# A change to a kernel

A Trainium2 kernel in raw Bass. Each change is traced through the code before it is run; then its result is given, and at the end why.

## The inputs

The reference program's inputs, by name, type and shape:

~~~text
L0_attn_x: float32 [4, 512, 256]
L0_attn_wq_codes: float32 [256, 2048]
L0_attn_wq_scales: float32 [8, 2048]
L0_attn_bq: float32 [2048]
L0_attn_wk_codes: float32 [256, 2048]
L0_attn_wk_scales: float32 [8, 2048]
L0_attn_bk: float32 [2048]
L0_attn_wv_codes: float32 [256, 2048]
L0_attn_wv_scales: float32 [8, 2048]
L0_attn_bv: float32 [2048]
L0_attn_wo_codes: float32 [2048, 256]
L0_attn_wo_scales: float32 [64, 256]
L0_attn_bo: float32 [256]
L0_ffn_W: float32 [256, 256]
L0_ffn_gate_w: float32 [8, 256]
L0_ffn_A: float32 [8, 16, 256]
L0_ffn_B: float32 [8, 256, 16]
L0_c: float32 [4, 256]
L0_wmod: float32 [256, 1536]
~~~

## The kernel

This version passes the check below. Parts that the changes do not touch are left out, as marked.

~~~python
import concourse.bass as bass
from concourse import mybir
from contextlib import ExitStack
def kernel_body(
    nc: bass.Bass,
    x: bass.AP,
    wq_codes: bass.AP,
    wq_scales: bass.AP,
    bq: bass.AP,
    wk_codes: bass.AP,
    wk_scales: bass.AP,
    bk: bass.AP,
    wv_codes: bass.AP,
    wv_scales: bass.AP,
    bv: bass.AP,
    wo_codes: bass.AP,
    wo_scales: bass.AP,
    bo: bass.AP,
    ffn_w: bass.AP,
    gate_w: bass.AP,
    lora_a: bass.AP,
    lora_b: bass.AP,
# ... lines 23 to 25 left out
):
    f32 = mybir.dt.float32
    f32r = mybir.dt.float32r
    ALU = mybir.AluOpType
    ACT = mybir.ActivationFunctionType
    AX = mybir.AxisListType
    B, S, D = x.shape
    FEAT = wq_codes.shape[1]
    HD = 128
    P = 128
    PAIRS = FEAT // (2 * HD)
    PW = 2 * HD
    DC = D // P
    QT = S // P
    BLK = D // wq_scales.shape[0]
    NB = P // BLK
    SPB = 2
    SPP = SPB * B
    EXP, RANK = lora_a.shape[0], lora_a.shape[1]
    ER = EXP * RANK
    O = ffn_w.shape[0]
    LORA_ALPHA = 16.0
    EPS = 1e-5
    MODS = wmod.shape[1] // P
    SA, CA, GA, SB, CB, GB = (DC * i for i in range(6))
    NT = B * QT
    SCORE_SCALE = float(HD) ** -0.5
    assert D == 256 and S == 512 and ER == P and B == 4
    with ExitStack() as ctx:
        def sb(name, shape, dt=f32):
            return ctx.enter_context(nc.sbuf_tensor(name, shape, dt))
        def sem(name):
            return ctx.enter_context(nc.semaphore(name))
        ident = sb("ident", [P, P])
        x_nat = sb("x_nat", [P, NT, D])
        hT_hi = sb("hT_hi", [P, DC, B * S], f32r)
        hT_lo = sb("hT_lo", [P, DC, B * S], f32r)
        hT32 = sb("hT32", [P, 2, S])
# ... lines 64 to 66 left out
        w_hi = {m: sb(f"w{m}_hi", [P, 2, PW], f32r) for m in "qkvo"}
        w_lo = {m: sb(f"w{m}_lo", [P, 2, PW], f32r) for m in "qkvo"}
        stage = sb("stage", [P, 8, 2 * PW])
        def staged(i):
            return {m: stage[:, i + 2 * "qkvo".index(m)].rearrange("p (c n) -> p c n", c=2) for m in "qkvo"}
        codes, scales = staged(0), staged(1)
        w32 = scales
# ... lines 74 to 79 left out
        G = P // 32
# ... lines 81 to 94 left out
        NH = FEAT // P
        VECS = 3 * NH
# ... lines 97 to 103 left out
        modT = sb("modT", [P, MODS, B])
# ... lines 105 to 112 left out
        ones = sb("ones", [P, 1, 1])
        one = ones[:, 0]
# ... lines 115 to 136 left out
        GROUPS = ((0, 1, 2), (3,))
        GT = 3 * QT
# ... lines 139 to 144 left out
        wmat = scratch[:, 5 * GT * EXP:5 * GT * EXP + NT * EXP].rearrange("p (t e) -> p t e", e=EXP)
        def bank(name):
            return ctx.enter_context(nc.psum_tensor(name, [P, S], f32))
        score_ps = [bank(f"score{i}") for i in range(QT)]
        qv_ps, ky_ps = bank("qv"), bank("ky")
        o_ps = [bank("o"), bank("y")]
        y_ps = [o_ps[1], score_ps[3]]
        y_end = [score_ps[2], o_ps[0]]
        end_ps = [*score_ps[0:3], qv_ps]
        f_banks = [*score_ps[0:2], *y_ps, score_ps[2], score_ps[0], o_ps[0], ky_ps]
        ident_0, ident_ok, iota_ok, half_ok = (sem(n) for n in ("ident_0", "ident_ok", "iota_ok", "half_ok"))
        ld_c, c_tr, ld_vec, vec_tr, vec_ok, ld_wmod, ld_wmod2, ld_ffn = (
            sem(n) for n in ("ld_c", "c_tr", "ld_vec", "vec_tr", "vec_ok", "ld_wmod", "ld_wmod2", "ld_ffn"))
        ld_x_first, ld_x1_first, ld_b = sem("ld_x_first"), sem("ld_x1_first"), sem("ld_b")
        ld_x = [sem(f"ld_x{b}") for b in range(B)]
        ld_w = {m: sem(f"ld_w{m}") for m in "qkvo"}
        ld_w_first = {m: sem(f"ld_w{m}_first") for m in "qkvo"}
        ld_rows = {m: sem(f"ld_rows_{m}") for m in "qkv"}
        h0_hi, h1_hi, shift0_ok, z_act_ok = sem("h0_hi"), sem("h1_hi"), sem("shift0_ok"), sem("z_act_ok")
        half_mm, half_hi, half_lo = ({m: sem(f"{m}_half_{n}") for m in "qk"} for n in ("mm", "hi", "lo"))
        rows_zero, block_zero = sem("rows_zero"), sem("block_zero")
        block_ok, rows_mm = sem("block_ok"), {m: sem(f"rows_{m}_mm") for m in "qkv"}
        c_exped, silu_step, mod_mm, mod_ok = (sem(n) for n in ("c_exped", "silu_step", "mod_mm", "mod_ok"))
        mod2_mm, guard_step, guard_ok, gate_tr, gate_ev, gate_kept, ld_ga, ld_gb = (
            sem(n) for n in ("mod2_mm", "guard_step", "guard_ok", "gate_tr", "gate_ev", "gate_kept", "ld_ga", "ld_gb"))
        bo_mm, bo_ok, bv_zero, ld_bo, bv_ok, ga_bo_ok = (sem(n) for n in ("bo_mm", "bo_ok", "bv_zero", "ld_bo", "bv_ok", "ga_bo_ok"))
        zb_ok, shift_ok, zin_ok, hb_hi = sem("zb_ok"), sem("shift_ok"), sem("zin_ok"), sem("hb_hi")
        end_tr, end_hi_ok, p_lo_dve = sem("end_tr"), sem("end_hi_ok"), sem("p_lo_dve")
        dense_mm, neg_ok = sem("dense_mm"), sem("neg_ok")
        xb_ok = [sem(f"xb_ok{b}") for b in range(B)]
        silu_ok = sem("silu_ok")
        bias_ok = sem("bias_ok")
        ffn_tr, ffn_ev = sem("ffn_tr"), sem("ffn_ev")
        ln_step, ln_var, ln_rstd, z_ok = (sem(n) for n in ("ln_step", "ln_var", "ln_rstd", "z_ok"))
        h_tr, h_ev, h_hi, h_lo = (sem(n) for n in ("h_tr", "h_ev", "h_hi", "h_lo"))
        w_prod = {m: sem(f"w{m}_prod") for m in "qkvo"}
        wq_scaled = sem("wq_scaled")
        w_hi_ok = {m: sem(f"w{m}_hi_ok") for m in "qkvo"}
# ... lines 183 to 196 left out
        gate_dram = nc.dram_tensor("gate_rows", (B, 2, D), f32, kind="Internal").ap()
        mod_cols = wmod.rearrange("(c p) n -> p c n", p=P)
        CODES = dict(q=wq_codes, k=wk_codes, v=wv_codes, o=wo_codes)
        SCALES = dict(q=wq_scales, k=wk_scales, v=wv_scales, o=wo_scales)
        LDW = 16 * 3
        LDW_FIRST = 16 * 5
        INPUT_AT = {1: 2, 3: 3}
        INPUT_BANKS = {0: score_ps[2:4], 1: o_ps, 2: o_ps, 3: (o_ps[0], ky_ps)}
        def batch_of(s):
            return (s % SPP) // SPB
        def tokens(b):
            return slice(b * S, (b + 1) * S)
        def ag_view(b, u):
            return (qv_ps if b else y_ps[0], ky_ps)[u][:, 0:2 * (ER + EXP)].rearrange("p (t n) -> p t n", t=2)
        def v_view(bank):
            return bank[:, :].rearrange("p (t f) -> p t f", t=2)
        def hwT_bank(b):
            return qv_ps
        MOVED = 16 * G * G
        def landed(p, s):
            return MOVED * (SPP // 2) * p + MOVED * (s // 2 + 1)
        def flat(v):
            return v.rearrange("p i k q -> p (i k q)")
        def turned(par, kt):
            return pT32[:, par, :, :, kt, :].rearrange("p a i q -> p i a q")
        def load_weights(queue, m, p):
# ... lines 223 to 230 left out
            cols = CODES[m].rearrange("(c p) f -> p c f", p=P)
            queue.dma_start(codes[m][:, :, :], cols[:, :, bass.ds(PW * p, PW)]).then_inc(ld_w[m], 16)
            for c in range(DC):
                start = PW * p + c * NB * FEAT
                src = bass.AP(SCALES[m].tensor, start, [[FEAT, NB], [0, BLK], [1, PW]])
                queue.dma_start(scales[m][:, c], src).then_inc(ld_w[m], 16)
        def load_first(queue, m):
            if m == "o":
                rows = CODES[m].rearrange("(h p) d -> p h d", p=P)[:, 0:2]
            else:
                rows = CODES[m].rearrange("(c p) f -> p c f", p=P)[:, :, 0:PW]
            queue.dma_start(codes[m][:, :, :], rows).then_inc(ld_w_first[m], 16)
            if m == "o":
                for a in range(NB):
                    src = bass.AP(SCALES[m].tensor, a * D, [[0, BLK], [NB * D, 2], [1, PW]])
                    queue.dma_start(scales[m][BLK * a:BLK * (a + 1)], src).then_inc(ld_w_first[m], 16)
        def load_rows(queue, m):
            src = bass.AP(SCALES[m].tensor, 0, [[FEAT, NB], [NB * FEAT, 2], [1, PW]])
            queue.wait_ge(rows_zero, 1 + "kqv".index(m))
            queue.dma_start(scale_rows[m][0:NB], src).then_inc(ld_rows[m], 16)
        def first_scales(m):
            return {"q": o_ps[0], "k": o_ps[1], "v": score_ps[1]}[m][:, :].rearrange("p (c n) -> p c n", c=2)
        mod_banks = (ky_ps, qv_ps)
        half_banks = dict(q=(qv_ps, o_ps[0]), k=(ky_ps, o_ps[1]))
        def half_tokens(u):
            return slice(u * S // 2, (u + 1) * S // 2)
        def split(t, kt):
            return t[:, kt].rearrange("p (i a q) -> p i a q", i=QT, a=G)
# ... lines 259 to 266 left out
            def load_x(b):
                sp.dma_start(x_nat[:, b * QT:(b + 1) * QT], x[b].rearrange("(p t) d -> p t d", p=P)).then_inc(ld_x[b], 16)
# ... lines 269 to 278 left out
            def pair(p, first=False, last=False):
                for s in range(SPP - 1 if last else SPP):
                    n = SPP * p + s
                    par = s % 2
                    sp.wait_ge(pB_ok, QT * (n + 1))
                    for a in range(G):
                        for g in range(G):
                            sp.dma_start(flat(pT32[32 * g:32 * (g + 1), par, a]),
                                         flat(pB[32 * a:32 * (a + 1), par, g])).then_inc(p_land[par], 16)
# ... lines 288 to 297 left out
        def _(pool):
# ... lines 299 to 303 left out
            pool.memset(minus_half[:, :], -0.5).then_inc(half_ok, 1)
            pool.memset(ones[:, :, :], 1.0).then_inc(half_ok, 1)
            pool.memset(minus_one[:, :], -1.0).then_inc(half_ok, 1)
            for e in range(EXP):
                pool.memset(iota8[:, :, e:e + 1], float(e)).then_inc(iota_ok, 1)
            pool.wait_ge(half_ok, 3)
            def inverse_std(i):
                pool.wait_ge(ln_var, i + 1)
                if 0 < i < 2 * B - 1:
                    pool.tensor_tensor(mv[:, i % B, :, 0], mv[:, i % B, :, 0], minus_one[:, :].to_broadcast([P, QT]),
                                       ALU.mult).then_inc(neg_ok, 1)
                pool.tensor_tensor(rstd[:, i % B], var_eps[:, i % B], minus_half[:, :].to_broadcast([P, QT]),
                                   ALU.pow).then_inc(ln_rstd, 1)
                if 0 < i < 2 * B - 1:
                    pool.wait_ge(ln_rstd, i + 1)
                    pool.wait_ge(neg_ok, i)
                    pool.tensor_tensor(shift[:, i % B], rstd[:, i % B], mv[:, i % B, :, 0], ALU.mult).then_inc(shift_ok, 1)
            def product(m, p):
                if isinstance(p, int) and p == 0:
                    pool.wait_ge(ld_w_first[m], LDW_FIRST)
                else:
                    pool.wait_ge(ld_w[m], LDW * p)
                if m == "q":
                    pool.wait_ge(wq_scaled, p)
                pool.tensor_tensor(w32[m][:, :, :], codes[m][:, :, :], scales[m][:, :, :], ALU.mult).then_inc(w_prod[m], 1)
            def parts(m, p, j):
                if m == "v":
                    cut, done = (slice(None), slice(None), slice(None)), p
                elif m == "o":
                    cut, done = (slice(None), j, slice(None)), 2 * p + j
                else:
                    cut, done = (slice(None), slice(None), slice(j * HD, (j + 1) * HD)), 2 * p + j
                pool.wait_ge(w_prod[m], p + 1)
                pool.tensor_tensor(w_hi[m][cut], w32[m][cut], one[:, 0:1].to_broadcast([P, PW]) if m == "o" else ones[:, 0:1].to_broadcast([P, 2, HD if m in "qk" else PW]), ALU.mult).then_inc(w_hi_ok[m], 1)
                pool.wait_ge(w_hi_ok[m], done + 1)
                pool.tensor_tensor(w_lo[m][cut], w32[m][cut], w_hi[m][cut].bitcast(f32), ALU.subtract).then_inc(w_ok[m], 1)
            def input_lo(b):
                for c in range(DC):
                    if b == 1 and c == 0:
                        pool.wait_ge(h_hi, 2)
                    elif b == 1:
                        pool.wait_ge(h1_hi, 1)
                    else:
                        pool.wait_ge(hb_hi, DC * (b - 2) + c + 1)
                    pool.tensor_tensor(hT_lo[:, c, tokens(b)], hT32[:, c], hT_hi[:, c, tokens(b)].bitcast(f32),
                                       ALU.subtract).then_inc(h_lo, 1)
            def prob_low(n, par, kts=range(QT)):
                for kt in kts:
                    pool.wait_ge(p_hi_ok, QT * n + kt + 1)
                    pool.tensor_tensor(split(pT_lo, kt), turned(par, kt), split(pT_hi, kt).bitcast(f32),
                                       ALU.subtract).then_inc(p_lo_ok, 1)
            inverse_std(0)
            parts("k", 0, 0)
            parts("q", 0, 0)
            parts("q", 0, 1)
            inverse_std(1)
            parts("v", 0, 0)
            parts("k", 0, 1)
            def gate(b):
                pool.wait_ge(y_ok, QT * (SPP * (PAIRS - 1) + SPB * (b + 1)))
                pool.wait_ge(ld_ga, 16)
                pool.tensor_tensor(y_acc[:, b * QT:(b + 1) * QT], y_acc[:, b * QT:(b + 1) * QT],
                                   ga_row[:, b:b + 1].to_broadcast([P, QT, D]), ALU.mult).then_inc(yg_ok[b], 1)
            def add_gated_bo(b):
                pool.wait_ge(ld_ga, 16)
                pool.wait_ge(bo_ok, 1)
                if b >= 2:
                    pool.wait_ge(xb_ok[b - 2], 1)
                pool.tensor_tensor(ga_bo[:, b % 2], ga_row[:, b], bo_row[:, :], ALU.mult).then_inc(ga_bo_ok, 1)
                pool.wait_ge(ga_bo_ok, b + 1)
                pool.tensor_tensor(x_nat[:, b * QT:(b + 1) * QT], x_nat[:, b * QT:(b + 1) * QT],
                                   ga_bo[:, b % 2:b % 2 + 1].to_broadcast([P, QT, D]), ALU.add).then_inc(xb_ok[b], 1)
            def times_gb(b):
                pool.wait_ge(ffn_ev, 2)
                pool.wait_ge(ld_gb, 16)
                pool.tensor_tensor(w_gb[b], wT[:, :, :], gb_row[:, b:b + 1].to_broadcast([P, DC, O]), ALU.mult).then_inc(wg_ok[b], 1)
                pool.tensor_tensor(b_gb[b], bT[:, :], gb_row[:, b], ALU.mult).then_inc(wg_ok[b], 1)
            def pair(p, first=False, last=False):
                for s in range(SPP):
# ... lines 383 to 393 left out
                    elif not last:
# ... lines 395 to 402 left out
                        elif s > 5:
                            if s == 7:
                                pool.wait_ge(w_hi_ok["v"], p + 2)
                                pool.tensor_tensor(w_lo["v"][:, :, :], w32["v"][:, :, :], w_hi["v"][:, :, :].bitcast(f32),
                                                   ALU.subtract).then_inc(w_ok["v"], 1)
# ... lines 408 to 440 left out
            N = SPP * PAIRS
            def weighted_rows(b):
                g = (0, 0, 0, 1)[b]
                pool.wait_ge(wmat_ok, g + 1)
                rows = lora[b].rearrange("p t (e r) -> p (t e) r", e=EXP)
                weights = wmat[:, b * QT:(b + 1) * QT].rearrange("p t e -> p (t e)")
                pool.tensor_tensor(rows, rows, weights.unsqueeze(2).to_broadcast([P, QT * EXP, RANK]), ALU.mult).then_inc(hw_ok, 1)
            inverse_std(B + 1)
            gate(2)
            pool.wait_ge(yg_ok[2], 1)
            pool.wait_ge(xb_ok[2], 1)
            rows = slice(2 * QT, 3 * QT)
            pool.tensor_tensor(x_nat[:, rows], y_acc[:, rows], x_nat[:, rows], ALU.add).then_inc(x1_ok, 1)
            inverse_std(B + 2)
            inverse_std(B + 3)
# ... lines 456 to 458 left out
        def _(act):
# ... lines 460 to 468 left out
            def scale_codes(p):
                act.wait_ge(ld_w["q"], LDW * p)
                act.wait_ge(w_prod["q"], p)
                act.activation(codes["q"][:, :, :], codes["q"][:, :, :], ACT.Copy, scale=SCORE_SCALE).then_inc(wq_scaled, 1)
            def modulation_out(c):
                act.wait_ge(mod_mm, c + 1)
                act.activation(modT[:, SA + c], mod_banks[c][:, 0:B], ACT.Copy).then_inc(mod_ok, 1)
                act.activation(modT[:, CA + c], mod_banks[c][:, B:2 * B], ACT.Copy, bias=1.0).then_inc(mod_ok, 1)
                act.wait_ge(mod_ok, 2 * (c + 1))
            def input_high(b, c, bank):
                act.wait_ge(h_tr, DC * b + c + 1)
                if b:
                    act.wait_ge(h_lo, DC * (b - 1) + c + 1)
                act.activation(hT32[:, c], bank[:, :], ACT.Identity, bias=modT[:, SA + c, b:b + 1],
                               scale=modT[:, CA + c, b:b + 1]).then_inc(h_ev, 1)
            act.wait_ge(shift0_ok, 1)
            act.activation(z[:, 0, QT - 1], x_nat[:, QT - 1], ACT.Identity, bias=shift[:, 0, QT - 1:QT],
                           scale=rstd[:, 0, QT - 1:QT]).then_inc(z_act_ok, 1)
            for c in range(DC):
                modulation_out(c)
                input_high(0, c, score_ps[2 + c])
            act.wait_ge(h_ev, 2)
            act.activation(hT_hi[:, 1, tokens(0)], hT32[:, 1], ACT.Copy).then_inc(h0_hi, 1)
            act.wait_ge(vec_tr, 1)
            act.activation(vecT[:, NH:VECS], score_ps[0][:, NH:VECS], ACT.Copy).then_inc(vec_ok, 1)
            act.activation(vecT[:, 0:NH], score_ps[0][:, 0:NH], ACT.Copy, scale=SCORE_SCALE).then_inc(vec_ok, 1)
            act.wait_ge(vec_ok, 2)
            act.activation(bias_now[:, 0:2], bias[:, 0:2, 0:2], ACT.Copy).then_inc(bias_ok, 1)
            act.wait_ge(bias_ok, 1)
            def q_high(count, j):
                act.wait_ge(q_mm, count)
                act.activation(q_hi[:, :], qv_ps[:, :], ACT.Identity, bias=bias_now[:, 0, j:j + 1]).then_inc(q_hi_ok, 1)
            def k_high(count, j):
                act.wait_ge(k_mm, count)
                act.activation(k_hi[:, :], ky_ps[:, :], ACT.Identity, bias=bias_now[:, 1, j:j + 1]).then_inc(k_hi_ok, 1)
            def v_out(count, par, half, bank=qv_ps):
                act.wait_ge(v_mm, count)
                act.activation(v_hi[:, par, 2 * half:2 * half + 2, :], v_view(bank), ACT.Copy).then_inc(v_hi_ok, 1)
            def o_high(count, bank=o_ps[0]):
                act.wait_ge(o_mm, count)
                act.activation(o_hi[:, :], bank[:, :], ACT.Copy).then_inc(o_hi_ok, 1)
            def prob_high(par, have, to=pT_hi):
                act.wait_ge(p_land[par], have)
                for kt in range(QT):
                    act.activation(split(to, kt), turned(par, kt), ACT.Copy).then_inc(p_hi_ok, 1)
            def mod_columns(first, count):
                return o_ps[1][:, first * B:(first + count) * B].rearrange("p (j b) -> p j b", b=B)
            def normalise(b, tiles):
                act.wait_ge(shift_ok, b)
                if b >= 2:
                    act.wait_ge(h_tr, DC * (b - 1))
                for t in tiles:
                    act.activation(z[:, b % 2, t], x_nat[:, b * QT + t], ACT.Identity, bias=shift[:, b, t:t + 1],
                                   scale=rstd[:, b, t:t + 1]).then_inc(zin_ok, 1)
            def input_cast(b, c):
                act.wait_ge(h_ev, DC * b + c + 1)
                act.activation(hT_hi[:, c, tokens(b)], hT32[:, c], ACT.Copy).then_inc(hb_hi, 1)
            def ffn_normalise(b):
                act.wait_ge(shift_ok, B + b)
                for t in range(QT):
                    act.activation(z_2[:, t] if b == 2 else z[:, b % 2, t], x_nat[:, b * QT + t], ACT.Identity, bias=shift[:, b, t:t + 1],
                                   scale=rstd[:, b, t:t + 1]).then_inc(zb_ok, 1)
            def ffn_input_out(b, c, bank):
                act.wait_ge(z2_tr, DC * b + (c + 1 if b else DC))
                act.activation(h2T[b][:, c], bank[:, :], ACT.Identity, bias=modT[:, SB + c, b:b + 1],
                               scale=modT[:, CB + c, b:b + 1]).then_inc(z2_ev, 1)
            def lora_out(b):
                for u in range(2):
                    act.wait_ge(ag_mm, 2 * b + u + 1)
                    t = b * QT + 2 * u
                    act.activation(lora[b][:, 2 * u:2 * u + 2], ag_view(b, u)[:, :, 0:ER], ACT.Copy).then_inc(ag_ev, 1)
                    act.activation(logit[:, t:t + 2], ag_view(b, u)[:, :, ER:ER + EXP], ACT.Copy).then_inc(ag_ev, 1)
            def half_high(m, u):
                act.wait_ge((half_mm[m], {"q": q_mm, "k": k_mm}[m])[u], 1)
                act.activation({"q": q_hi, "k": k_hi}[m][:, half_tokens(u)], half_banks[m][u][:, 0:S // 2], ACT.Identity,
                               bias=bias_now[:, "qk".index(m), 0:1]).then_inc((half_hi[m], {"q": q_hi_ok, "k": k_hi_ok}[m])[u], 1)
            for m in "kq":
                for u in range(2):
                    half_high(m, u)
            normalise(1, range(3))
            def pair(p, first=False, last=False):
                for s in range(SPP):
# ... lines 551 to 561 left out
                    if first and s == 6:
                        act.wait_ge(gate_tr, 1)
                        act.activation(ga_row[0:B, 0:2], o_ps[0][0:B, :].rearrange("b (h d) -> b h d", h=2), ACT.Copy).then_inc(gate_ev, 1)
                        act.wait_ge(gate_ev, 1)
                        act.dma_start(gate_dram, ga_row[0:B, 0:2]).then_inc(gate_kept, 16)
# ... lines 567 to 570 left out
                    if last and s == 2:
                        act.wait_ge(ld_ga, 16)
                        act.wait_ge(bo_mm, 1)
                        act.activation(bo_row[:, :], ky_ps[:, 0:D], ACT.Copy).then_inc(bo_ok, 1)
                    if last and s == 3:
                        act.wait_ge(ffn_tr, 1)
                        act.wait_ge(w_ok["o"], 2 * PAIRS)
                        act.wait_ge(bv_ok, 2 * PAIRS)
                        act.activation(wT[:, :, :], ky_ps[:, :].rearrange("p (c o) -> p c o", c=DC), ACT.Copy).then_inc(ffn_ev, 1)
                    if last and s == 4:
                        act.wait_ge(ffn_tr, 2)
                        act.activation(bT[:, :], o_ps[0][:, 0:O], ACT.Copy).then_inc(ffn_ev, 1)
                        act.wait_ge(ffn_tr, 3)
                        act.activation(agT[:, :, :], ky_ps[:, 0:DC * (ER + EXP)].rearrange("p (c o) -> p c o", c=DC),
                                       ACT.Copy).then_inc(ffn_ev, 1)
                    if s == SPP - 1 and not last:
                        act.wait_ge(w_prod["v"], p + 2)
                        act.activation(w_hi["v"][:, :, :], w32["v"][:, :, :], ACT.Copy).then_inc(w_hi_ok["v"], 1)
                    for i in range(QT):
                        if start and i == QT - 1:
# ... lines 591 to 608 left out
                    if not end:
# ... lines 610 to 623 left out
                        if start:
                            for c in range(DC):
                                input_high(1, c, INPUT_BANKS[1][c])
                            act.wait_ge(h_ev, DC + 2)
                            act.activation(hT_hi[:, 1, tokens(1)], hT32[:, 1], ACT.Copy).then_inc(h1_hi, 1)
                    if first and s == 1:
                        act.wait_ge(mod2_mm, 1)
                        act.activation(modT[:, GA:CB], mod_columns(0, CB - GA), ACT.Copy).then_inc(mod_ok, 1)
                        act.activation(modT[:, CB:GB], mod_columns(CB - GA, DC), ACT.Copy, bias=1.0).then_inc(mod_ok, 1)
                        act.activation(modT[:, GB:GB + DC], mod_columns(GB - GA, DC), ACT.Copy).then_inc(mod_ok, 1)
                    if not start:
                        prob_high((s - 1) % 2, landed(p, s - 1), end_hi[:, 0] if end else pT_hi)
                    if s == SPP - 2 and not last:
                        act.wait_ge(k_hi_ok, n + 2)
                        act.activation(bias_now[:, :], bias[:, 0:2, bass.ds(2 * p + 2, 2)], ACT.Copy).then_inc(bias_ok, 1)
                        act.wait_ge(bias_ok, p + 2)
                    if not last and s < 4:
# ... lines 641 to 660 left out
            N = SPP * PAIRS
            def odds(g):
                act.wait_ge(margin_ok, g + 1)
                gt = QT * len(GROUPS[g])
                act.activation(top[:, 4, 0:gt], top[:, 3, 0:gt], ACT.Exp).then_inc(e2_ok, 1)
            def weighted_lora_out(b):
                act.wait_ge(hw_tr, b + 1)
                act.activation(hwT[b], hwT_bank(b)[:, :], ACT.Copy).then_inc(hwT_ok, 1)
            def ffn_input_high(b):
                for c in range(DC):
                    ffn_input_out(b, c, (qv_ps, ky_ps)[c])
            for kt in range(QT):
                act.wait_ge(end_tr, kt + 1)
                act.activation(end_hi[:, 1, kt], end_ps[kt][:, :], ACT.Copy).then_inc(end_hi_ok, 1)
            o_high(N - 1, ky_ps)
            ffn_normalise(1)
# ... lines 677 to 692 left out
        def _(dve):
# ... lines 694 to 697 left out
            dve.wait_ge(block_zero, 1)
            dve.tensor_copy(block_rows[0:NB], ident[0:NB, 0:NB].unsqueeze(2).to_broadcast([NB, NB, BLK])).then_inc(block_ok, 1)
            dve.wait_ge(c_exped, 1)
            dve.tensor_scalar(c_exp[:, :], c_exp[:, :], 1.0, None, ALU.add).then_inc(silu_step, 1)
            dve.wait_ge(silu_step, 1)
            dve.reciprocal(c_exp[:, :], c_exp[:, :]).then_inc(silu_step, 1)
            dve.wait_ge(silu_step, 2)
            dve.tensor_tensor(c_silu[:, :], c_exp[:, :], qv_ps[:, 0:B * DC], ALU.mult).then_inc(silu_ok, 1)
            steps = [0]
            def link(ins):
                steps[0] += 1
                ins.then_inc(ln_step, 1)
                dve.wait_ge(ln_step, steps[0])
            def row_statistics(b, t):
                dve.bn_stats(stats[:, b, t], x_nat[:, b * QT + t]).then_inc(ln_step, 1)
                steps[0] += 1
            def aggregate(b):
                dve.wait_ge(ln_step, steps[0])
                for t in range(QT):
                    dve.bn_aggr(mv[:, b, t], stats[:, b, t]).then_inc(ln_step, 1)
                steps[0] += QT
            def add_eps(b):
                dve.wait_ge(ln_step, steps[0])
                dve.tensor_scalar(var_eps[:, b], mv[:, b, :, 1], EPS, None, ALU.add).then_inc(ln_var, 1)
            def variances(b):
                aggregate(b)
                add_eps(b)
            def statistics(b):
                for t in range(QT):
                    row_statistics(b, t)
                variances(b)
            def normalise(i, tiles=range(QT)):
                b = i % B
                dve.wait_ge(ln_rstd, i + 1)
                for t in tiles:
                    dve.scalar_tensor_tensor(out=z[:, b % 2, t], in0=x_nat[:, b * QT + t], scalar=mv[:, b, t, 0:1],
                                             in1=rstd[:, b, t:t + 1].to_broadcast([P, D]), op0=ALU.subtract,
                                             op1=ALU.mult).then_inc(z_ok, 1)
            def input_hi(b, c):
                dve.wait_ge(h_ev, DC * b + c + 1)
                dve.tensor_copy(hT_hi[:, c, tokens(b)], hT32[:, c]).then_inc(h_hi, 1)
            def input_lo(b, c):
                if c:
                    dve.wait_ge(h0_hi, 1)
                else:
                    dve.wait_ge(h_hi, 1)
                dve.tensor_tensor(hT_lo[:, c, tokens(b)], hT32[:, c], hT_hi[:, c, tokens(b)].bitcast(f32),
                                  ALU.subtract).then_inc(h_lo, 1)
            def magnitude_guard(part):
                v = modT[:, :, :].rearrange("p (t k) b -> p t k b", t=2)[:, :, GA:GA + DC]
                tmp = [guard[:, i] for i in range(2)]
                if part == 0:
                    dve.wait_ge(mod_ok, 7)
                    dve.tensor_scalar(tmp[0], v, -1.0, None, ALU.mult).then_inc(guard_step, 1)
                elif part == 1:
                    dve.wait_ge(guard_step, 1)
                    dve.scalar_tensor_tensor(out=tmp[0], in0=tmp[0], scalar=0.25, in1=v, op0=ALU.max, op1=ALU.max).then_inc(guard_step, 1)
                elif part == 2:
                    dve.tensor_scalar(tmp[1], v, 0.0, 2.0, ALU.is_ge, ALU.mult).then_inc(guard_step, 1)
                else:
                    dve.wait_ge(guard_step, 3)
                    dve.scalar_tensor_tensor(out=v, in0=tmp[1], scalar=-1.0, in1=tmp[0], op0=ALU.add,
                                             op1=ALU.mult).then_inc(guard_ok, 1)
            for t in range(QT):
                if t % 2 == 0:
                    dve.wait_ge((ld_x_first, ld_x[0])[t // 2], 16)
                row_statistics(0, t)
            variances(0)
            dve.wait_ge(ln_rstd, 1)
            dve.scalar_tensor_tensor(out=shift[:, 0], in0=mv[:, 0, :, 0], scalar=-1.0, in1=rstd[:, 0], op0=ALU.mult,
                                     op1=ALU.mult).then_inc(shift0_ok, 1)
            normalise(0, range(QT - 1))
            def first_product(m):
                dve.wait_ge(ld_w_first[m], 16)
                dve.wait_ge(rows_mm[m], 1)
                dve.scalar_tensor_tensor(out=w32[m][:, :, :], in0=codes[m][:, :, :], scalar=SCORE_SCALE if m == "q" else 1.0,
                                         in1=first_scales(m), op0=ALU.mult, op1=ALU.mult).then_inc(w_prod[m], 1)
            first_product("k")
            first_product("q")
            dve.wait_ge(ld_x1_first, 16)
            row_statistics(1, 0)
            row_statistics(1, 1)
            input_hi(0, 0)
            input_lo(0, 0)
            input_lo(0, 1)
            dve.wait_ge(ld_x[1], 16)
            row_statistics(1, 2)
            row_statistics(1, 3)
            variances(1)
            dve.wait_ge(vec_ok, 2)
            def half_low(m, u):
                dve.wait_ge((half_hi[m], {"q": q_hi_ok, "k": k_hi_ok}[m])[u], 1)
                hi, lo = {"q": (q_hi, q_lo), "k": (k_hi, k_lo)}[m]
                dve.scalar_tensor_tensor(out=lo[:, half_tokens(u)], in0=half_banks[m][u][:, 0:S // 2],
                                         scalar=bias[:, "qk".index(m), 0:1], in1=hi[:, half_tokens(u)].bitcast(f32), op0=ALU.add,
                                         op1=ALU.subtract).then_inc((half_lo[m], {"q": q_ok, "k": k_ok}[m])[u], 1)
            def q_low(count, head):
                dve.wait_ge(q_hi_ok, count)
                dve.scalar_tensor_tensor(out=q_lo[:, :], in0=qv_ps[:, :], scalar=bias[:, 0, head], in1=q_hi[:, :].bitcast(f32),
                                         op0=ALU.add, op1=ALU.subtract).then_inc(q_ok, 1)
            def k_low(count, head):
                dve.wait_ge(k_hi_ok, count)
                dve.scalar_tensor_tensor(out=k_lo[:, :], in0=ky_ps[:, :], scalar=bias[:, 1, head], in1=k_hi[:, :].bitcast(f32),
                                         op0=ALU.add, op1=ALU.subtract).then_inc(k_ok, 1)
            def v_low(count, par, half, bank=qv_ps):
                dve.wait_ge(v_hi_ok, count)
                tiles = slice(2 * half, 2 * half + 2)
                dve.tensor_tensor(v_lo[:, par, tiles], v_view(bank), v_hi[:, par, tiles].bitcast(f32),
                                  ALU.subtract).then_inc(v_lo_ok, 1)
            def o_low(count, bank=o_ps[0]):
                dve.wait_ge(o_hi_ok, count)
                dve.tensor_tensor(o_lo[:, :], bank[:, :], o_hi[:, :].bitcast(f32), ALU.subtract).then_inc(o_ok, 1)
            def bv_through_wo(p, heads=range(2)):
                dve.wait_ge(w_prod["o"], p + 1)
                for j in heads:
                    bv_j = bias[:, 2, bass.ds(2 * p + j, 1)]
                    if isinstance(p, int) and p == 0 and j == 0:
                        dve.wait_ge(ld_bo, 16)
                    else:
                        dve.wait_ge(bv_ok, 2 * p + j)
                    dve.scalar_tensor_tensor(out=bv_wo, in0=w32["o"][:, j], scalar=bv_j, in1=bv_wo,
                                             op0=ALU.mult, op1=ALU.add).then_inc(bv_ok, 1)
            def y_view(t, banks):
                return banks[t // 2][:, (t % 2) * D:(t % 2 + 1) * D]
            def y_add(n, b, ring, fresh, banks=y_ps, tiles=range(QT)):
                dve.wait_ge(inv_ok, n + 1)
                for t in tiles:
                    if t % 2 == 0:
                        dve.wait_ge(y_mm, DC * n + t // 2 + 1)
                    rows = y_acc[:, b * QT + t]
                    if fresh:
                        dve.tensor_scalar(rows, y_view(t, banks), inv_sum[:, ring, t:t + 1], None, ALU.mult).then_inc(y_ok, 1)
                    else:
                        dve.scalar_tensor_tensor(out=rows, in0=y_view(t, banks), scalar=inv_sum[:, ring, t:t + 1], in1=rows,
                                                 op0=ALU.mult, op1=ALU.add).then_inc(y_ok, 1)
            half_low("k", 0)
            half_low("k", 1)
# ... lines 835 to 837 left out
            def head_slice(p, s):
                if s < 0:
                    h = 2 * p + s
                elif s >= SPP:
                    h = 2 * p + 2
                else:
                    h = 2 * p + s % 2
                return bass.ds(h, 1)
            def gate(b):
                dve.wait_ge(ld_ga, 16)
                dve.wait_ge(y_ok, QT * (SPP * (PAIRS - 1) + SPB * (b + 1)))
                dve.tensor_tensor(y_acc[:, b * QT:(b + 1) * QT], y_acc[:, b * QT:(b + 1) * QT],
                                  ga_row[:, b:b + 1].to_broadcast([P, QT, D]), ALU.mult).then_inc(yg_ok[b], 1)
            def attended(b):
                dve.wait_ge(yg_ok[b], 1)
                dve.wait_ge(xb_ok[b], 1)
                rows = slice(b * QT, (b + 1) * QT)
                dve.tensor_tensor(x_nat[:, rows], y_acc[:, rows], x_nat[:, rows], ALU.add).then_inc(x1_ok, 1)
                dve.wait_ge(x1_ok, b + 1)
            def prob_low(n, par, kts):
                for kt in kts:
                    dve.wait_ge(p_hi_ok, QT * n + kt + 1)
                    dve.tensor_tensor(split(end_lo[:, 0], kt), turned(par, kt), split(end_hi[:, 0], kt).bitcast(f32),
                                      ALU.subtract).then_inc(p_lo_dve, 1)
# ... lines 862 to 866 left out
                    def maximum(i):
                        dve.wait_ge(s_mm, QT * n + i + 1)
                        dve.tensor_reduce(neg_max[:, i:i + 1], score_ps[i][:, :], AX.X, ALU.max,
                                          negate=True).then_inc(max_ok, 1)
                    def inverse():
                        dve.wait_ge(exp_ok, QT * (n + 1))
                        dve.reciprocal(inv_sum[:, s % 4], row_sum[:, s % 2]).then_inc(inv_ok, 1)
                    def turn(i):
                        dve.wait_ge(exp_ok, QT * n + i + 1)
                        if i == 0 and not early:
                            dve.wait_ge(p_land[s % 2], landed(p, s - 2))
                        if i == QT - 1 and not early:
                            dve.wait_ge(p_lo_ok, QT * (n - 1))
                        dve.transpose(pB[:, s % 2, :, i].rearrange("p g k q -> p k g q"),
                                      prob[:, i].rearrange("p (k g q) -> p k g q", k=QT, g=G)).then_inc(pB_ok, 1)
# ... lines 882 to 949 left out
            N = SPP * PAIRS
            chained = [0]
            def chain(ins):
                chained[0] += 1
                ins.then_inc(router_step, 1)
                dve.wait_ge(router_step, chained[0])
            def wide(v):
                return v.unsqueeze(2).to_broadcast([P, v.shape[1], EXP])
            def router(g):
# ... lines 959 to 962 left out
                def row(i):
                    return top[:, i, 0:gt]
                def first_greatest(src, most, hot):
                    chain(dve.tensor_reduce(most, src, AX.X, ALU.max))
                    chain(dve.tensor_tensor(cand_, src, wide(most), ALU.is_equal))
                    chain(dve.scalar_tensor_tensor(out=cand_, in0=cand_, scalar=-float(EXP), in1=iota_,
                                                   op0=ALU.mult, op1=ALU.add))
                    chain(dve.tensor_reduce(row(7), cand_, AX.X, ALU.min))
                    chain(dve.tensor_tensor(hot, cand_, wide(row(7)), ALU.is_equal))
# ... lines 972 to 984 left out
                chain(dve.tensor_tensor(hot2_, hot2_, wide(row(6)), ALU.mult))
                dve.tensor_tensor(wmat[:, tiles], hot1_, hot2_, ALU.add).then_inc(wmat_ok, 1)
            def residual(b):
                for i in range(2 * b, 2 * b + 2):
                    dve.wait_ge(f_mm, i + 1)
                    dve.tensor_tensor(x_nat[:, 2 * i:2 * i + 2], f_banks[i][:, :].rearrange("p (t d) -> p t d", t=2),
                                      x_nat[:, 2 * i:2 * i + 2], ALU.add).then_inc(res_ok, 1)
            dve.wait_ge(iota_ok, EXP)
            def end_low(kt):
                dve.wait_ge(end_hi_ok, kt + 1)
                dve.tensor_tensor(end_lo[:, 1, kt], end_ps[kt][:, :], end_hi[:, 1, kt].bitcast(f32), ALU.subtract).then_inc(p_lo_dve, 1)
# ... lines 996 to 1018 left out
        def _(pe):
            def three(dst, a, b_, first, last):
                (a_hi, a_lo), (b_hi, b_lo) = a, b_
                pe.matmul(dst, a_hi, b_hi, start=first, stop=False)
                pe.matmul(dst, a_hi, b_lo, start=False, stop=False)
                return pe.matmul(dst, a_lo, b_hi, start=False, stop=last)
            def keep_busy(count, bank):
                for i in range(count):
                    pe.transpose(bank[:, (i % QT) * P:(i % QT + 1) * P], ident[:, :], ident[:, :])
# ... lines 1028 to 1032 left out
            def spread_rows(m):
                pe.wait_ge(block_ok, 1)
                pe.wait_ge(ld_rows[m], 16)
                for c in range(2):
                    ins = pe.matmul(first_scales(m)[:, c], block_rows[:, :, :].rearrange("a b q -> a (b q)"), scale_rows[m][:, c],
                                    start=True, stop=True)
                ins.then_inc(rows_mm[m], 1)
# ... lines 1040 to 1042 left out
            for t in (0, 3, 1, 2):
                if t < QT - 1:
                    pe.wait_ge(z_ok, t + 1)
                else:
                    pe.wait_ge(z_act_ok, 1)
                for u in range(DC):
                    ins = pe.transpose(INPUT_BANKS[0][u][:, t * P:(t + 1) * P], z[:, 0, t, u * P:(u + 1) * P], ident[:, :])
# ... lines 1050 to 1060 left out
            def transpose_input(b):
                pe.wait_ge(zin_ok, QT * b)
                banks = INPUT_BANKS[b]
                for c in range(DC):
                    for t in range(QT):
                        ins = pe.transpose(banks[c][:, t * P:(t + 1) * P], z[:, b % 2, t, c * P:(c + 1) * P], ident[:, :])
                    ins.then_inc(h_tr, 1)
# ... lines 1068 to 1070 left out
            def project_halves(m, mm):
                if m == "k":
                    order = [(c, u) for c in range(DC) for u in range(2)]
                else:
                    order = [(c, u) for u in range(2) for c in range(DC)]
                for c, u in order:
                    pe.wait_ge(h_lo, c + 1)
                    cut = (slice(None), c, slice(0, HD))
                    ins = three(half_banks[m][u][:, 0:S // 2], (w_hi[m][cut], w_lo[m][cut]),
                                (hT_hi[:, c, half_tokens(u)], hT_lo[:, c, half_tokens(u)]), c == 0, c == DC - 1)
                    if c == DC - 1:
                        ins.then_inc((half_mm[m], mm)[u], 1)
            def project(dst, m, j, b):
                for c in range(DC):
                    cut = (slice(None), c, slice(j * HD, (j + 1) * HD))
                    ins = three(dst[:, :], (w_hi[m][cut], w_lo[m][cut]),
                                (hT_hi[:, c, tokens(b)], hT_lo[:, c, tokens(b)]), c == 0, c == DC - 1)
                return ins
            def project_v(b, half, bank=qv_ps, tiles=range(2)):
                for t in tiles:
                    first = b * S + (2 * half + t) * P
                    for c in range(DC):
                        cut = (slice(None), c, slice(first, first + P))
                        ins = three(bank[:, t * PW:(t + 1) * PW], (hT_hi[cut], hT_lo[cut]),
                                    (w_hi["v"][:, c], w_lo["v"][:, c]), c == 0, c == DC - 1)
                return ins
# ... lines 1097 to 1104 left out
            def weighted(n, vpar, j):
                for kt in range(QT):
                    pe.wait_ge(p_lo_ok, QT * n + kt + 1)
                    cut = (slice(None), vpar, kt, slice(j * HD, (j + 1) * HD))
                    ins = three(o_ps[0][:, :], (v_hi[cut], v_lo[cut]), (pT_hi[:, kt], pT_lo[:, kt]), kt == 0, kt == QT - 1)
                ins.then_inc(o_mm, 1)
            def weighted_end(j, bank):
                for kt in range(QT):
                    pe.wait_ge(p_lo_dve, QT * j + kt + 1)
                    cut = (slice(None), (B - 1) % 2, kt, slice(j * HD, (j + 1) * HD))
                    ins = three(bank[:, :], (v_hi[cut], v_lo[cut]), (end_hi[:, j, kt], end_lo[:, j, kt]), kt == 0, kt == QT - 1)
                ins.then_inc(o_mm, 1)
            def end_transposes():
                pe.wait_ge(exp_ok, QT * SPP * PAIRS)
                pe.wait_ge(ag_ev, QT)
                pe.wait_ge(v_lo_ok, SPP * PAIRS)
                for kt in range(QT):
                    for i in range(QT):
                        ins = pe.transpose(end_ps[kt][:, i * P:(i + 1) * P], prob[:, i, kt * P:(kt + 1) * P], ident[:, :])
                    ins.then_inc(end_tr, 1)
            def out_project(t, j, banks=y_ps):
                cut = (slice(None), slice(t * P, (t + 1) * P))
                ins = three(banks[t // 2][:, (t % 2) * D:(t % 2 + 1) * D], (o_hi[cut], o_lo[cut]),
                            (w_hi["o"][:, j], w_lo["o"][:, j]), True, True)
                if t % 2:
                    ins.then_inc(y_mm, 1)
            def modulation_columns(part):
                for j in range(2 * part, 2 * part + 2):
                    for c in range(DC):
                        ins = pe.matmul(o_ps[1][:, j * B:(j + 1) * B], wmod_2[:, c, j * P:(j + 1) * P], silu[:, c],
                                        start=(c == 0), stop=(c == DC - 1))
                return ins
            def gate_rows(bank):
                for i, m in enumerate((GA, GA + 1, GB, GB + 1)):
                    ins = pe.transpose(bank[0:B, i * P:(i + 1) * P], modT[:, m, :], ident[:, :])
                return ins
            def bo_everywhere():
                pe.wait_ge(bv_ok, 2 * PAIRS)
                pe.matmul(ky_ps[:, 0:D], one[:, 0:1].to_broadcast([P, P]), bv_wo, start=True, stop=True).then_inc(bo_mm, 1)
            def ffn_dense_weights():
                pe.wait_ge(ld_ffn, 16 * 3)
                for c in range(DC):
                    for r in range(O // P):
                        ins = pe.transpose(ky_ps[:, c * O + r * P:c * O + (r + 1) * P], w_raw[:, r, c * P:(c + 1) * P], ident[:, :])
                ins.then_inc(ffn_tr, 1)
            def ffn_router_weights():
                for c in range(DC):
                    at = c * (ER + EXP)
                    pe.transpose(ky_ps[:, at:at + ER], a_raw[:, c * P:(c + 1) * P], ident[:, :])
                    ins = pe.transpose(ky_ps[:, at + ER:at + ER + EXP], g_raw[:, c * P:(c + 1) * P], ident[0:EXP, 0:EXP])
                ins.then_inc(ffn_tr, 1)
            def ffn_lora_weights():
                pe.wait_ge(ld_b, 16 * (O // P))
                for r in range(O // P):
                    ins = pe.transpose(o_ps[0][:, r * P:(r + 1) * P], b_raw[:, r].rearrange("p e r -> p (e r)"), ident[:, :])
                ins.then_inc(ffn_tr, 1)
# ... lines 1161 to 1173 left out
            def lora_rows(b):
                pe.wait_ge(z2_ev, DC * (b + 1))
                for t in range(QT):
                    for c in range(DC):
                        ins = pe.matmul(ag_view(b, t // 2)[:, t % 2], h2T[b][:, c, t * P:(t + 1) * P], agT[:, c],
                                        start=(c == 0), stop=(c == DC - 1))
                    if t % 2:
                        ins.then_inc(ag_mm, 1)
            def f_tile(b, k):
                return f_banks[2 * b + k // 2][:, (k % 2) * D:(k % 2 + 1) * D]
            def dense(b, half, tiles=None):
                pe.wait_ge(wg_ok[b], 2)
                for k in tiles or range(2 * half, 2 * half + 2):
                    for c in range(DC):
                        ins = pe.matmul(f_tile(b, k), h2T[b][:, c, k * P:(k + 1) * P], w_gb[b][:, c],
                                        start=(c == 0 and k % 2 == 0), stop=False)
                ins.then_inc(dense_mm, 1)
            def lora_transpose(b):
                pe.wait_ge(hw_ok, b + 1)
                if b:
                    pe.wait_ge(hwT_ok, b)
                for t in range(QT):
                    ins = pe.transpose(hwT_bank(b)[:, t * P:(t + 1) * P], lora[b][:, t], ident[:, :])
                ins.then_inc(hw_tr, 1)
            def lora_add(b):
                pe.wait_ge(hwT_ok, b + 1)
                for k in range(QT):
                    ins = pe.matmul(f_tile(b, k), hwT[b][:, k * P:(k + 1) * P], b_gb[b], start=False, stop=(k % 2 == 1))
                    if k % 2:
                        ins.then_inc(f_mm, 1)
# ... lines 1204 to 1324 left out
            N = SPP * PAIRS
# ... lines 1326 to 1362 left out
_INS = ["L0_attn_x", "L0_attn_wq_codes", "L0_attn_wq_scales", "L0_attn_bq", "L0_attn_wk_codes", "L0_attn_wk_scales",
        "L0_attn_bk", "L0_attn_wv_codes", "L0_attn_wv_scales", "L0_attn_bv", "L0_attn_wo_codes", "L0_attn_wo_scales",
        "L0_attn_bo", "L0_ffn_W", "L0_ffn_gate_w", "L0_ffn_A", "L0_ffn_B", "L0_c", "L0_wmod"]
_OUTS = [((4, 512, 256), "float32")]
def kernel(**inputs):
# ... lines 1368 to 1373 left out
    for name in _INS:
        a = _np.ascontiguousarray(inputs[name])
        arrays[f"in_{name}_dram"] = a
        args.append(nc.dram_tensor(f"in_{name}_dram", a.shape, _mybir.dt.from_np(a.dtype), kind="ExternalInput").ap())
    for i, (shape, dtype) in enumerate(_OUTS):
        dt = _mybir.dt.from_np(_np.dtype(dtype))
        args.append(nc.dram_tensor(f"out_{i}_dram", shape, dt, kind="ExternalOutput").ap())
# ... lines 1381 to 1385 left out
~~~

## The check

Each version is built for the chip and then run in the instruction-level simulator with its race detector on. The run must end, and the outputs must be finite and agree with the reference within bounds. A version can fail by a data race, a semaphore race, a deadlock, NaN or inf, wrong values, a read of memory that it has not written, or a refusal by the build. The simulator fills memory that was never written with NaN and refuses most reads of bytes that still belong to an earlier tile. The race detector takes semaphore waits and drains, with what follows from them, as order. Queue order serves between TensorE's matmuls and transposes, except in the row-tile case below; on another engine it does not order a compute instruction's write after an earlier compute instruction's read, whatever the distance. It also counts as data races, when nothing orders them, two engines on one PSUM bank and 32-partition quadrant, reads included; two matmuls from different row tiles of one tiling mode into one bank and quadrant; and two Pool instructions in which different Q7 cores both read or both write the same 16 partitions, the cores being counted from each operand's start partition. A wait on an engine's compute instruction covers its earlier compute instructions. Most reads of SBUF or PSUM bytes last written under another tensor's name are refused, padding included.

## Change 1, to the kernel above

~~~diff
--- before.py
+++ after.py
@@ -334,13 +334,17 @@
                 else:
                     cut, done = (slice(None), slice(None), slice(j * HD, (j + 1) * HD)), 2 * p + j
                 pool.wait_ge(w_prod[m], p + 1)
-                pool.tensor_tensor(w_hi[m][cut], w32[m][cut], one[:, 0:1].to_broadcast([P, PW]) if m == "o" else ones[:, 0:1].to_broadcast([P, 2, HD if m in "qk" else PW]), ALU.mult).then_inc(w_hi_ok[m], 1)
+                first_q = m == "q" and isinstance(p, int) and p == 0
+                if not (first_q and j == 1):
+                    pool.tensor_tensor(w_hi[m][cut], w32[m][cut], one[:, 0:1].to_broadcast([P, PW]) if m == "o" else ones[:, 0:1].to_broadcast([P, 2, HD if m in "qk" else PW]), ALU.mult).then_inc(w_hi_ok[m], 1)
                 pool.wait_ge(w_hi_ok[m], done + 1)
+                if first_q:
+                    pool.wait_ge(h_lo, j + 1)
                 pool.tensor_tensor(w_lo[m][cut], w32[m][cut], w_hi[m][cut].bitcast(f32), ALU.subtract).then_inc(w_ok[m], 1)
             def input_lo(b):
                 for c in range(DC):
                     if b == 1 and c == 0:
-                        pool.wait_ge(h_hi, 2)
+                        pool.wait_ge(h_hi, 1)
                     elif b == 1:
                         pool.wait_ge(h1_hi, 1)
                     else:
@@ -487,14 +491,15 @@
             for c in range(DC):
                 modulation_out(c)
                 input_high(0, c, score_ps[2 + c])
-            act.wait_ge(h_ev, 2)
-            act.activation(hT_hi[:, 1, tokens(0)], hT32[:, 1], ACT.Copy).then_inc(h0_hi, 1)
             act.wait_ge(vec_tr, 1)
             act.activation(vecT[:, NH:VECS], score_ps[0][:, NH:VECS], ACT.Copy).then_inc(vec_ok, 1)
             act.activation(vecT[:, 0:NH], score_ps[0][:, 0:NH], ACT.Copy, scale=SCORE_SCALE).then_inc(vec_ok, 1)
             act.wait_ge(vec_ok, 2)
             act.activation(bias_now[:, 0:2], bias[:, 0:2, 0:2], ACT.Copy).then_inc(bias_ok, 1)
             act.wait_ge(bias_ok, 1)
+            act.wait_ge(w_prod["q"], 1)
+            act.wait_ge(w_hi_ok["q"], 1)
+            act.activation(w_hi["q"][:, :, HD:2 * HD], w32["q"][:, :, HD:2 * HD], ACT.Copy).then_inc(w_hi_ok["q"], 1)
             def q_high(count, j):
                 act.wait_ge(q_mm, count)
                 act.activation(q_hi[:, :], qv_ps[:, :], ACT.Identity, bias=bias_now[:, 0, j:j + 1]).then_inc(q_hi_ok, 1)
@@ -736,11 +741,14 @@
             def input_hi(b, c):
                 dve.wait_ge(h_ev, DC * b + c + 1)
                 dve.tensor_copy(hT_hi[:, c, tokens(b)], hT32[:, c]).then_inc(h_hi, 1)
+            def first_input_hi(c):
+                dve.wait_ge(h_tr, c + 1)
+                dve.wait_ge(mod_ok, 2 * (c + 1))
+                dve.tensor_scalar(hT_hi[:, c, tokens(0)], INPUT_BANKS[0][c][:, :], modT[:, CA + c, 0:1], modT[:, SA + c, 0:1],
+                                  ALU.mult, ALU.add).then_inc(h0_hi, 1)
             def input_lo(b, c):
-                if c:
-                    dve.wait_ge(h0_hi, 1)
-                else:
-                    dve.wait_ge(h_hi, 1)
+                dve.wait_ge(h0_hi, c + 1)
+                dve.wait_ge(h_ev, c + 1)
                 dve.tensor_tensor(hT_lo[:, c, tokens(b)], hT32[:, c], hT_hi[:, c, tokens(b)].bitcast(f32),
                                   ALU.subtract).then_inc(h_lo, 1)
             def magnitude_guard(part):
@@ -777,8 +785,9 @@
             dve.wait_ge(ld_x1_first, 16)
             row_statistics(1, 0)
             row_statistics(1, 1)
-            input_hi(0, 0)
+            first_input_hi(0)
             input_lo(0, 0)
+            first_input_hi(1)
             input_lo(0, 1)
             dve.wait_ge(ld_x[1], 16)
             row_statistics(1, 2)
~~~

### Trace

**1. The hunks in order.**
- Pool `parts`: for `q`, pair 0, the `j == 1` high part goes. Both low parts gain `pool.wait_ge(h_lo, j + 1)`. Touches `w_hi["q"]`, `w_hi_ok["q"]`, `w_ok["q"]`, `h_lo`.
- Pool `input_lo`, `b == 1`, `c == 0`: the wait on `h_hi` falls from 2 to 1.
- ACT: the cast of `hT32[:, 1]` into `hT_hi` goes, with its wait `h_ev >= 2` and its `h0_hi` increment. A cast of `w32["q"]` columns 128 to 255 into `w_hi["q"]` comes in, after waits on `w_prod["q"]` and `w_hi_ok["q"]`.
- DVE: new `first_input_hi(c)` reads PSUM `INPUT_BANKS[0][c]`, which is `score_ps[2 + c]`, plus `modT`. It writes `hT_hi` and increments `h0_hi`. `input_lo` now waits `h0_hi >= c + 1` and `h_ev >= c + 1`.
- DVE sequence: `input_hi(0, 0)` becomes `first_input_hi(0)`, and `first_input_hi(1)` is added before `input_lo(0, 1)`.

**2. Counts of `w_hi_ok["q"]`.** Pool `parts("q", 0, 0)` raises it to 1 and waits for `done + 1` = 1. ACT waits `w_hi_ok["q"] >= 1`, then raises it to 2. Pool `parts("q", 0, 1)` has `done` = 1 and waits for 2. Can one wait be met by either engine's increment? The ACT increment exists only behind a wait for Pool's, so value 1 is Pool's and 2 is ACT's. For pair 1, j = 0, `done` = 2 and the wait is for 3, as before. The total per pair is kept, so the sequence is closed.

**3. Data under the moved cast.** ACT reads `w32["q"]` after `act.wait_ge(w_prod["q"], 1)`, the increment of DVE's `first_product("q")`. Every byte read was written there. Pool's subtract for j = 1 waits for `w_hi_ok["q"]` 2, so the ACT write lands first. The two halves of `w_hi` are column-disjoint. Both operands are SBUF and legal for a scalar-engine copy.

**4. Can Pool's new `h_lo` waits deadlock?** Pool stops in `parts("q", 0, 0)` until DVE has run `input_lo(0, 0)`. That needs `h_ev >= 1` from ACT and `h0_hi >= 1` from DVE. ACT's `input_high(0, c, ...)` needs `h_tr` and, inside `modulation_out`, `mod_mm`. For b = 0 the printed ACT line skips the `h_lo` wait. The batch-0 transposes need `z_ok` and `z_act_ok`, whose DVE and ACT producers rest on `inverse_std(0)`, which Pool has already issued.

Pool's `inverse_std(1)` comes after both q parts. It is needed by ACT `normalise(1, range(3))` through `shift_ok`, which ACT issues after the new cast. DVE's `variances(1)` follows `input_lo(0, 1)`, and nothing DVE issues up to there waits on Pool's q parts. ACT reaches the new cast after `vec_tr`, with no wait printed there on Pool beyond `w_hi_ok["q"]` 1, which Pool raises before its first `h_lo` wait. No cycle is visible. Part of PE's startup order is left out, so the PE side rests on printed lines only.

**5. Count of `h_hi`.** Formerly `input_hi(0, 0)` raised it to 1, and a later call, not printed, supplied 2 for batch 1. With the first call gone, the remaining increment for batch 1 is number 1, which matches `pool.wait_ge(h_hi, 1)`. `h0_hi` now counts 1 and 2, both by DVE, and `input_lo` waits for `c + 1`. Other users of `h_hi` would be on unprinted lines.

**6. Operands of `first_input_hi`.** One tensor input comes from PSUM, and the two `[P, 1]` scalars are SBUF fp32 columns of `modT`. The Trainium skill on PSUM allows VectorE one PSUM tensor input and does not count pointer scalars. `modT[:, CA + c]` and `modT[:, SA + c]` are covered by `mod_ok >= 2(c + 1)`, because `modulation_out(c)` raises `mod_ok` twice per c. The bank holds the transposes once `h_tr >= c + 1`. The value may round differently from ACT's affine, but `hT_lo` is formed as `hT32` minus that same `hT_hi`, so the split still sums correctly.

**7. Who else touches that bank?** ACT runs `act.activation(hT32[:, c], bank[:, :], ACT.Identity, ...)` with `bank` = `score_ps[2 + c]`, over all 128 partitions and 512 columns. Its gates are `h_tr >= c + 1` and, from `modulation_out(c)`, `mod_ok >= 2(c + 1)`. DVE's new read has exactly these gates: `dve.wait_ge(h_tr, c + 1)` and `dve.wait_ge(mod_ok, 2 * (c + 1))`. Is there an order between the two reads? The old `input_hi` waited for `h_ev`, so it followed ACT's read, and it read SBUF `hT32` rather than the bank.

**8. Trip c = 0.** `mod_ok` reaches 2 and both engines become free to read `score_ps[2]`. The DVE wait on `h_ev >= 1` stands in `input_lo(0, 0)`, after `first_input_hi(0)`, so it cannot order that read. ACT waits on no `h0_hi`. DVE's earlier waits are on loads, `rows_mm`, `ln_*` and the like. An order through `rows_mm` would need an unprinted PE wait that covers ACT's read, so this trip is nearly certain.

**9. Trip c = 1.** DVE has by then seen `h_ev` 1, which covers ACT's read of `score_ps[2]` only. Before `first_input_hi(1)` it waits for `h_tr` 2 and `mod_ok` 4. ACT's `mod_ok` 4 is raised by the instruction just before its read of `score_ps[3]`. The wait for `h_ev >= 2` comes only in `input_lo(0, 1)`, after the DVE read. ACT has no wait on DVE between. No left-out line lies between these printed instructions on either engine, so the pair is unordered on every schedule.

**10. Does read against read count?** The Trainium skill's PSUM page says a ScalarE read and a VectorE read on one bank and quadrant raise `PSUM_COLLISION`, and that colliding readers mostly get wrong data. The check counts two engines on one bank and quadrant, reads included, as a data race. All four quadrants are shared here.

**11. Remaining places.** Overwriting `hT32` for batch 1 still waits for `h_lo`. PE's first projections wait for `h_lo >= c + 1`, which follows `first_input_hi(c)` in DVE's waits, so the removed ACT cast leaves `hT_hi` covered.

**12. Weighing.** The semaphore counts, the weight split and the data sources hold as far as printed. The unordered ACT and DVE reads of `score_ps[3]`, and very likely `score_ps[2]`, come early in the kernel and need no special timing to be unordered. The forecast is a data race in the form of a PSUM bank conflict.

Verdict before the run: it fails with a data race (chance of passing: 4 in 100).

### Result

The version failed with a data race.

~~~text
PsumBankConflict: PSUM bank conflict (core 0): Activation READ(score2) and the earlier DVE READ(score2) both use PSUM bank 2, partitions 0-31, and nothing orders them: the earlier instruction is DVE instruction #26 and engine Activation is only synchronized with DVE instructions through #21.
Prior Instruction I-2120 : DVE TensorScalarPtr wait:S[mod_ok]>=2 out=[dt.float32r@hT_hi_set:[[4096, 128], [1, 512]]] in=[dt.float32@score2_set:[[512, 128], [1, 512]], dt.float32@modT_set+8:[[48, 128], [1, 1]], dt.float32@modT_set:[[48, 128], [1, 1]]] op0=AluOpType.mult reverse0=False op1=AluOpType.add reverse1=False apply_transpose=False is_tensor_scalar_addr=False is_scalar_tensor_tensor=False is_tensor_tensor_scan=False negate_second_output=False  update:S[h0_hi]++1
Current Instruction I-1089 : ACT Activation wait:S[h_tr]>=1 out=[dt.float32@hT32_set:[[1024, 128], [1, 512]]] in=[dt.float32@score2_set:[[512, 128], [1, 512]], dt.float32@modT_set:[[48, 128], [1, 1]], dt.float32@modT_set+8:[[48, 128], [1, 1]], 0] func=ActivationFunctionType.Identity  update:S[h_ev]++1
~~~

## Trying a fix

Steps 7 to 9 found it. The message is step 8's trip: DVE I-2120, waiting for `mod_ok` 2, and ACT I-1089 share `score2`, bank 2. A repair must put each DVE bank read after ACT's, in `first_input_hi`, so that `score3` is covered too.

~~~diff
--- before.py
+++ after.py
@@ -745,4 +745,5 @@
                 dve.wait_ge(h_tr, c + 1)
                 dve.wait_ge(mod_ok, 2 * (c + 1))
+                dve.wait_ge(h_ev, c + 1)
                 dve.tensor_scalar(hT_hi[:, c, tokens(0)], INPUT_BANKS[0][c][:, :], modT[:, CA + c, 0:1], modT[:, SA + c, 0:1],
                                   ALU.mult, ALU.add).then_inc(h0_hi, 1)
~~~

`h_ev` at `c + 1` is raised by ACT's read of the same bank, so both trips become ordered. ACT needs no DVE increment from `first_input_hi` before raising it, so no cycle arises, and no count changes. Remaining risk: left-out PE code may rewrite these banks after `h_ev` alone, or use `h0_hi` or `h_hi` with the old counts. Printed projections wait for `h_lo`, which follows the DVE read. Chance of passing: 80 in 100.

The patched version passed the check.

The run confirms that `dve.wait_ge(h_ev, c + 1)` orders the `score2` pair and leaves no later fault in the check; the patched version was not run on a chip. The patch cures the fault and keeps DVE's reads from PSUM, but gives up their overlap with ACT's reads of the same bank. "A repair must put each DVE bank read after ACT's" is too strong: the check asks for an order, and either direction gives one. The later `h_ev` wait in `input_lo` is now redundant.

## Why change 1 failed

The rule that decides comes from the check, which counts two engines on one PSUM bank and quadrant, reads included.

In the original kernel DVE's `input_hi(0, 0)` waited for ACT's `h_ev` and read `hT32` in SBUF, and ACT itself cast `hT32[:, 1]`, so DVE read neither bank there.

The PSUM page measures a ScalarE read overlapping a VectorE read in one bank and quadrant as `PSUM_COLLISION`, mostly with wrong data, so a chip is exposed whenever the two overlap; not run.

The trace in hindsight. Steps 7 and 8 decided it, and they hold: equal gates on ACT and DVE, with the `h_ev` wait placed after the DVE read. The result settles step 8's doubt about an order through `rows_mm`, since the reported pair is `score2`. Step 9's `score3` pair follows from the printed lines but is not named by the message; in the patched version the added wait orders both pairs. Steps 4 and 5 rested partly on left-out lines: PE's startup order and the `h_hi` increment of batch 1. The patched version keeps the change's `pool.wait_ge(h_hi, 1)` and passes, which fits step 5's count.

To carry over. When an engine's source is moved from an SBUF copy to the PSUM bank behind it, check that its read is ordered against every access of another engine to that bank and quadrant, reads included. A producer semaphore on which both readers wait releases both and orders neither before the other.
